# A change to a kernel

A Trainium2 kernel in raw Bass. Each change is traced through the code before it is run; then its result is given, and at the end why.

## The inputs

From the reference program:

~~~python
kernel_name = 'mk_cond_resid_d4_seqx_r4_9d0153'
~~~

The reference program's inputs, by name, type and shape:

~~~text
x: float32 [32, 64, 1024]
itok_B_78_3631: int32 [32]
itok_B_0_15: int32 [32]
itok_B_1_14: int32 [32]
itok_B_2_6: int32 [32]
L0_cond_log_dt: float32 [64]
L0_cond_C: float32 [64, 64, 2]
L0_cond_log_A_real: float32 [64, 64]
L0_cond_A_imag: float32 [64, 64]
L0_cond_D: float32 [64]
L1_cond_weight: float32 [16, 1024, 1024]
L2_cond_weight: float32 [16, 1024, 1024]
L3_cond_W_gate: float32 [2752, 1024]
L3_cond_W_up: float32 [2752, 1024]
L3_cond_W_down: float32 [1024, 2752]
L3_cond_A_gate: float32 [1, 16, 16, 1024]
L3_cond_B_gate: float32 [1, 16, 2752, 16]
L3_cond_A_up: float32 [1, 16, 16, 1024]
L3_cond_B_up: float32 [1, 16, 2752, 16]
L3_cond_A_down: float32 [1, 16, 16, 2752]
L3_cond_B_down: float32 [1, 16, 1024, 16]
~~~

## The kernel

This version passes the check below. Parts that the changes do not touch are left out, as marked.

~~~python
import math
from contextlib import ExitStack
import concourse.bass as bass
from concourse import mybir
F32 = mybir.dt.float32
F32R = mybir.dt.float32r
I32 = mybir.dt.int32
ALU = mybir.AluOpType
ACT = mybir.ActivationFunctionType
P = 128
B, H, L = 32, 64, 1024
LT = L // P
# ... lines 13 to 16 left out
CH = 8
NCHUNK = H // CH
AHEAD = 2
TG = 2
RING = 4
PAIRS = CH // TG
assert PAIRS == RING == 4
WC = 4
WK = LT // 2
# ... lines 26 to 28 left out
SPARE = 3
# ... lines 30 to 32 left out
HALF = FF % P
TILE = 512
NTILE = ROWS // TILE
TB = TILE // H
R = 16
NST = 2
SEQ = B // NST
GR = 4
GS = SEQ // GR
GC = GS * H
KH = LT // 2
OPS_AT = 32768
ROWS_AT = OPS_AT + (18 * TILE + TILE) * 4
SPLIT = 8
GATHERED = SEQ * 3 * 16
TURN = 4
CHUNK_LINKS = 12
assert HALF == P // 2 and ROWS_AT == (B + SPARE) * LT * H * 4
A11, S2, A12, S1, S3, A22, S4 = range(7)
B11, T2, B21, T1, T3, T4, B22 = range(7)
K0, K1 = S3, S4
HI = [6, 0, 8, 1, 12, 10, 4]
# ... lines 55 to 67 stand in the diff
WHOLE_SPANS = ((0, 4 * H), (4 * H, 8 * H), (2 * H, 6 * H))
RANK_ROWS = (((0, 0, 48), (48, 0, 48), (96, 0, 32)),
             ((0, 80, 48), (48, 80, 48), (96, 96, 32)),
             ((0, 48, 32), (32, 48, 32), (64, 32, 64)))
RANK_LOADS = 16 * sum(len(pieces) for pieces in RANK_ROWS)
CHOSEN = (((0, 0, 48), (48, 64, 48), (96, 0, 32)),
          ((0, 16, 48), (48, 80, 48), (96, 32, 32)),
          ((0, 48, 16), (16, 0, 16), (32, 112, 16), (48, 64, 16), (64, 32, 32), (96, 0, 32)))
assert GC == 4 * H and 2 * GC == TILE and TERMS_AT[2] + GC == TERMS
# ... lines 77 to 80 left out
SIDE_AT = {p: sum(SIDES[q] for q in DOWN[:i]) for i, p in enumerate(DOWN)}
ROW_AT = {p: sum(ROWS_OF[q] for q in DOWN[:i]) for i, p in enumerate(DOWN)}
# ... lines 83 to 90 left out
RAWS = 3
BANKS = {"d1": 0, "d5": 4, "d2": 0, "l11": 0, "d6": 4, "d4": 0, "l21": 0, "d7": 4, "d3": 0, "l12": 0, "l22": 4}
NSUM, NTAKE = 4 * GROUPS, 14
# ... lines 94 to 117 left out
def build(nc, ins, out):
    with ExitStack() as ctx:
        sem = lambda name: ctx.enter_context(nc.semaphore(name))
        def sb(stack, name, shape, dt=F32):
            return stack.enter_context(nc.sbuf_tensor(name, shape, dt))
# ... lines 123 to 130 left out
        X = sb(Xs, "X", [P, B + SPARE, LT, H])
        region = nc.sbuf_base
        REGION = 100 * 1024
        with ExitStack() as s:
            toep = sb(s, "toep", [P, RING, TG, L])
            u = sb(s, "u", [P, RING, TG, LT, B])
            urev = sb(s, "urev", [P, RING, TG, LT, B])
# ... lines 138 to 148 left out
            ang = sb(s, "ang", [P, CH, 2 * KB])
            turn = sb(s, "turn", [P, CH, 2 * KB])
            mag = sb(s, "mag", [P, CH, 2 * KB])
            red = sb(s, "red", [P, CH, 2 * KB])
            red2 = sb(s, "red2", [P, CH, KB])
            sin1 = sb(s, "sin1", [P, CH, 2 * KB])
            sin2 = sb(s, "sin2", [P, CH, KB])
            ge = sb(s, "ge", [P, CH, 2 * KB])
            ksb = sb(s, "ksb", [KB, CH, KB])
# ... lines 158 to 160 left out
            seqs = sb(s, "seqs", [2, B])
# ... lines 162 to 169 left out
        with ExitStack() as s:
            sb(s, "below_lmask", [P, 12 * KH * TILE])
            lmask = sb(s, "lmask", [P, LT, B])
        with ExitStack() as s:
            sb(s, "below_masked", [P, (14 * KH + 10) * TILE])
            masked = sb(s, "masked", [P, 2, 2, LT, B])
        with ExitStack() as s:
            parts = [sb(s, f"part{k}", [P, WK, WN], F32R) for k in range(4)]
            rh = sb(s, "rh", [P, LT, 2 * H], F32R)
            rl = sb(s, "rl", [P, LT, 2 * H], F32R)
            prod = sb(s, "prod", [2 * H, L])
            sb(s, "below_parts", [P, 6 * KH * TILE - (nc.sbuf_base - region) // 4])
            parts += [None, None] + [sb(s, f"part{k}", [P, WK, WN], F32R) for k in range(6, 10)]
            wh, wl = ([parts[k] for k in places] for places in (CHUNK_HI, CHUNK_LO))
            sb(s, "gap", [P, (region + REGION - nc.sbuf_base) // 4])
            W = sb(s, "W", [P, WC, WK, WN])
# ... lines 186 to 200 left out
        with placed(0) as s:
# ... lines 202 to 205 left out
            tm = sb(s, "tm", [P, 2, 2, TERMS], F32R)
            tt0 = sb(s, "tt0", [P, 2, TILE], F32R)
            assert nc.sbuf_base <= floor + OPS_AT
        with placed(OPS_AT) as s:
# ... lines 210 to 214 left out
            rows = [sb(s, f"rows{k}", [P, KH, TILE], F32R) for k in range(14)]
# ... lines 216 to 237 left out
        with placed(ROWS_AT - GC * 4, "sel") as s:
# ... lines 239 to 242 left out
        sel = (sel_ends[:, 0], sel_ends[:, 1], sel_rest[:])
# ... lines 244 to 271 left out
        ps = ctx.enter_context(nc.psum_tensor("ps", [P, 8, 512], F32))
# ... lines 273 to 284 left out
        u_in = [sem(f"u_in{i}") for i in range(RING)]
        toep_in = [sem(f"toep_in{i}") for i in range(RING)]
# ... lines 287 to 289 left out
        sin_done = sem("sin_done")
        ge_ready = sem("ge_ready")
        kmm_done = sem("kmm_done")
        k_copied = sem("k_copied")
        k_ready = sem("k_ready")
        k_out = sem("k_out")
# ... lines 296 to 301 stand in the diff
        mask_set = sem("mask_set")
        w_hi = sem("w_hi")
        w_lo = sem("w_lo")
        chunk_done = sem("chunk_done")
        rows_hi = sem("rows_hi")
        rows_cut = sem("rows_cut")
# ... lines 308 to 339 left out
        tm_set = sem("tm_set")
# ... lines 341 to 376 left out
        def bank(i):
            return ps[:, i, :]
        @block.sync
        def _(sp):
# ... lines 381 to 385 left out
            def load_inputs(g, i):
                chans = bass.ds(g * TG, TG)
                sp.dma_start(urev[:, i], ins["urev"][:, chans]).then_inc(u_in[i], 16)
                sp.dma_start(u[:, i], ins["u"][:, chans]).then_inc(u_in[i], 16)
            def load_toeplitz(g, i):
                base = kpad[bass.ds(g * TG, TG), 1:1 + L]
                src = bass.AP(tensor=base.tensor, offset=base.offset, ap=[[1, P], [KPAD, TG], [1, L]])
                sp.dma_start(toep[:, i], src).then_inc(toep_in[i], 16)
            def load_first_toeplitz():
                for e in range(TG):
                    base = kpad[e:e + 1, 1:1 + L]
                    src = bass.AP(tensor=base.tensor, offset=base.offset, ap=[[1, P], [KPAD, 1], [1, L]])
                    sp.dma_start(toep[:, 0, e:e + 1], src).then_inc(first_toep if e == 0 else toep_in[0], 16)
            def reload(c, k):
                q = c * PAIRS + k
                sp.wait_ge(conv_done, q - (RING - 1))
                if k == PAIRS:
                    sp.wait_ge(k_out, c * 16 + 32)
                load_toeplitz(q, k % RING)
                sp.wait_ge(x1_done, q - (RING - 1))
                load_inputs(q, k % RING)
            for q in range(RING):
# ... lines 408 to 410 left out
            for c in range(WC):
# ... lines 412 to 425 left out
            for layer, w in enumerate((ins["w1"], ins["w2"])):
                count = sp.value_load(counts[layer:layer + 1, 0:1], min_val=B // 2, max_val=STEPS)
                with sp.Fori(1 - layer, count) as it:
                    pick = sp.value_load(table[layer:layer + 1, 0, bass.ds(it, 1)],
                                         min_val=0, max_val=NPICK - 1)
                    for c in range(WC):
                        sp.wait_ge(w_lo, (it + before) * WC + (c + 1))
# ... lines 433 to 442 left out
            def load_ranks(st, u):
                for k, pieces in enumerate(RANK_ROWS):
                    for to, at, n in pieces:
                        src = lora_b[st, bass.ds(u, 1), at:at + n].rearrange("a r j w -> (a r) (j w)")
                        sp.dma_start(lraw[to:to + n, k].rearrange("p j c w -> p (j c w)"), src).then_inc(lraw_in, 16)
# ... lines 448 to 453 left out
            def first_loads():
# ... lines 455 to 460 left out
                sp.wait_ge(w_lo, before * WC + 3)
# ... lines 462 to 468 left out
                for k in range(2):
                    part = slice(k * SEQ, (k + 1) * SEQ)
                    sp.dma_start(xs[:, part], X[:, part]).then_inc(x_saved[k], 16)
# ... lines 472 to 493 left out
            def store_acts(st, u):
                rows = HALF if isinstance(u, int) and u == 0 else P
                for j, (act_, ready) in enumerate(((s0, V_ACT0), (s1, V_ACT1))):
                    sp.wait_ge(evict, emptied(st, u, ready))
                    sp.dma_start(acts[st, j, bass.ds(u, 1), 0:rows].rearrange("a p w -> (a p) w"),
                                 act_[0:rows]).then_inc(act_out, 16)
# ... lines 500 to 514 left out
            def load_side(st, n):
                p, g = PANELS[n]
                slot, to = side_in[n % RAWS], side_raw[n % RAWS]
# ... lines 518 to 537 left out
                else:
                    sp.dma_start(to[:, 0:TILE], ins["wd"][0, :, mine]).then_inc(slot, 32)
            def load_row(st, k):
# ... lines 541 to 545 left out
                elif k == 2:
                    sp.wait_ge(unit_step, at_step(st, FT - 1, P3))
                else:
                    sp.wait_ge(row_lo, row_panels(st, k - 2))
                to = row_raw[k % RAWS]
# ... lines 551 to 557 left out
                sp.dma_start(to, src).then_inc(row_in[k % RAWS], 16)
            def load_sums(st, g):
                if g == 0:
                    sp.wait_ge(unit_step, at_step(st, FT - 1, P2))
# ... lines 562 to 619 left out
            end = (NST - 1) * NTAKE
            sp.wait_ge(half_taken, 1)
            sp.dma_start(out[NTILE - 1, :, :, 0:2], resid[1][:, :, 0:2]).then_inc(last_out, 16)
            for ready, o in ((10, 2), (12, 4), (14, 6)):
                mine = slice(o, o + 2)
                sp.wait_ge(taken, end + ready)
# ... lines 626 to 628 left out
        def _(pool):
# ... lines 630 to 656 left out
            def gather_outer(st, s, units=slice(0, FT)):
                one = picked(st, s)
                g, rows = s // GS, slice(s % GS * R, (s % GS + 1) * R)
# ... lines 660 to 665 left out
            def clear(st):
                pool.memset(ahl[HALF:P].rearrange("p j h w -> p (j h w)").bitcast(F32), 0.0).then_inc(cleared, 1)
                pool.wait_ge(cleared, 2 * st + 1)
                pool.memset(tm[:, 1, 1, SPANS[0][1]:WHOLE_SPANS[0][1]].bitcast(F32), 0.0).then_inc(cleared, 1)
# ... lines 670 to 706 left out
            pool.memset(X[:, B:B + SPARE], 0.0).then_inc(consts, 1)
# ... lines 708 to 716 left out
            for s in range(SEQ):
                pool.wait_ge(conv_done, 2 * s + 1)
# ... lines 719 to 729 left out
            pool.tensor_copy(mask[HALF:P, 0:GC], mask[HALF:P, GC:TILE]).then_inc(mask_set, 1)
            pool.wait_ge(mask_set, 4)
            for k, pieces in enumerate(CHOSEN):
                for to, at, n in pieces:
                    last = pool.tensor_copy(sel[k][:, to:to + n], ident[:, at:at + n])
# ... lines 735 to 759 left out
        def _(act):
# ... lines 761 to 770 left out
            def kernel_out(c):
# ... lines 772 to 774 left out
                nc.scalar.activation(ksb[:], ps[0:KB, KBANK, 0:CH * KB].rearrange("a (c b) -> a c b", c=CH),
                                     ACT.Copy).then_inc(k_copied, 1)
                act.wait_ge(k_ready, c + 1)
                dst = kpad[bass.ds(c * CH, CH), P:KPAD].rearrange("c (a b) -> a c b", a=KB)
# ... lines 779 to 781 left out
            with act.Fori(1, NCHUNK) as c:
                sines(c)
                kernel_out(c)
            def cut_chunk(g, c):
                act.wait_ge(w_in[c], (g + 1) * 16)
                act.wait_ge(chunk_done, g * WC + (c + 1))
                nc.scalar.activation(wh[c][:], W[:, c], ACT.Copy).then_inc(w_hi, 1)
            def copy_product(g, o):
                act.wait_ge(chunk_done, g * WC + (o + 3 + WC))
                act.wait_ge(turned, g + 1)
                nc.scalar.activation(prod[:, o * WN:(o + 1) * WN], bank(o), ACT.Copy).then_inc(prod_copied, 1)
# ... lines 793 to 795 left out
            def step_rows_hi(seqs, g, half):
                act.wait_ge(chunk_done, g * WC + (2 * half + 2))
                mine = slice(half * WK, (half + 1) * WK)
                for k, seq in enumerate(seqs):
                    nc.scalar.activation(rh[:, mine, k * H:(k + 1) * H],
                                         X[:, bass.ds(seq, 1), mine].rearrange("p a l h -> p (a l) h"),
                                         ACT.Copy).then_inc(rows_hi, 1)
            def picked_step(it, g):
                cut_chunk(g, 0)
                seqs = places(it)
                act.wait_ge(step_added, g + 1)
                step_rows_hi(seqs, g, 0)
                cut_chunk(g, 1)
                copy_product(g - 1, 0)
                cut_chunk(g, 2)
                copy_product(g - 1, 1)
                step_rows_hi(seqs, g, 1)
                cut_chunk(g, 3)
            act.wait_ge(table_ready, 1)
            act.wait_ge(k_out, NCHUNK * 16)
            base = 0
            for layer in range(2):
                count = act.value_load(counts[layer:layer + 1, 0:1], min_val=B // 2, max_val=STEPS)
                seqs = places(0)
# ... lines 820 to 834 stand in the diff
                if layer == 0:
                    cut_chunk(base, 2)
                cut_chunk(base, 3)
                with act.Fori(1, count) as it:
                    picked_step(it, base + it)
                base = base + count
            last_step = base - 1
            def copy(to, src):
                return nc.scalar.activation(to, src, ACT.Copy)
            def by_rows(op):
                return op.rearrange("p l (b h) -> p b l h", h=H)
            def rows_in(st, j, half):
                b0 = st * SEQ + j * TB
                return X[:, b0:b0 + TB, half * KH:(half + 1) * KH]
            def operand_hi(i, src):
                copy(rows[HI[i]][:], src).then_inc(bop_hi, 1)
            def rows_hi_of(i, j, half):
                copy(by_rows(rows[HI[i]][:]), rows_in(0, j, half)).then_inc(bop_hi, 1)
            def blocks_hi_of(i, j, half):
                for k in range(KH):
                    b0 = j * TB
                    copy(rows[HI[i]][:, k].rearrange("p (b h) -> p b h", h=H),
                         X[:, b0:b0 + TB, half * KH + k]).then_inc(bop_hi, 1)
            def group_hi_of(g):
                act.wait_ge(group_in[g], 16)
                copy(group_hi[g].rearrange("p l (b r) -> p b l r", r=R), graw[:, g]).then_inc(ap_hi, 2)
            def raw_ready(count):
                act.wait_ge(t_raw, count)
            def projection_hi(st, g, half):
# ... lines 864 to 872 left out
                copy(way[:, :, mine], src[:, :, mine]).then_inc(ap_hi, 1)
            def half_unit_hi(st):
                if st == 0:
                    act.wait_ge(ap_lo, 4)
                    to = kop[:, 0], kop[:, 2]
                else:
                    act.wait_ge(panel_done, sides(st, 0))
                    to = oph[:, K0], oph[:, K1]
                act.wait_ge(raw_in[2], st * FT * 16 + 16)
                copy(to[0], raw[:, 2]).then_inc(op_hi, 3)
                act.wait_ge(raw_in[3], st * FT * 16 + 16)
                copy(to[1], raw[:, 3]).then_inc(op_hi, 4)
            def ranks_projected(st, j):
                act.wait_ge(tm_part, st * 2 + j + 1)
                copy(thl[j][0:HALF, 0], sraw[0:HALF, 2 + j])
                copy(thl[j][HALF:P, 1], sraw[HALF:P, 2 + j]).then_inc(tm_hi, 1)
                copy(thl[j][0:HALF, 1], sraw[HALF:P, 2 + j]).then_inc(tt_set, 1)
            def ranks_placed(st, j):
# ... lines 891 to 898 stand in the diff
                if not isinstance(u, int) or u > 0:
                    act.wait_ge(unit_step, at_step(st, u - 1, L12))
                copy(lt[:], lraw[:]).then_inc(lt_hi, 1)
            def down_ranks_hi(st, u, free):
                act.wait_ge(adraw_in, u * 16 + (st * FT * 16 + 16))
                act.wait_ge(unit_step, free)
                copy(adt[:, :, 0:HALF].rearrange("p g (s r) -> p g s r", r=R),
                     adraw[:].rearrange("p (g s) r -> p g s r", g=GR)).then_inc(ad_hi, 1)
            def hi(st, u, i):
# ... lines 908 to 911 left out
                else:
                    k = (S1, S2, S3, S4).index(i)
                    first = isinstance(u, int) and u == 1
                    act.wait_ge(sums, u * 4 + (st * 4 * (FT - 1) - 4 + ((1, 2, 3, 4) if first else (1, 3, 2, 4))[k]))
                    src = sraw[:, k]
                if isinstance(u, int) and u == 1:
                    if i in (K0, K1):
                        act.wait_ge(unit_step, at_step(st, 0, L12))
# ... lines 920 to 923 left out
                copy(oph[:, i], src).then_inc(op_hi, 1)
            def copy_p1(st, u):
                act.wait_ge(unit_step, at_step(st, u, P1))
                if not isinstance(u, int) or u > 1:
                    act.wait_ge(evict, emptied(st, u - 1, V_ACT0))
                copy(up0, bank(BANK_A)).then_inc(p1_copied, 1)
# ... lines 930 to 936 left out
            def act_t0(st, u):
                act.wait_ge(evict, emptied(st, u, V_ACT0))
                act.wait_ge(unit_step, at_step(st, u, AD))
                copy(ahl[:, 0, 0], s0).then_inc(act_hi, 1)
            def act_t1(st, u):
                act.wait_ge(evict, emptied(st, u, V_ACT1))
                copy(ahl[:, 1, 0], s1).then_inc(act_hi, 1)
            def half_unit(st):
# ... lines 945 to 954 left out
                down_ranks_hi(st, 0, at_step(st, 0, AD))
                act.wait_ge(evict, emptied(st, 0, V_ACT0))
                copy(ahl[0:HALF, 0, 0], s0[0:HALF]).then_inc(act_hi, 1)
                act.wait_ge(evict, emptied(st, 0, V_ACT1))
                copy(ahl[0:HALF, 1, 0], s1[0:HALF]).then_inc(act_hi, 1)
# ... lines 960 to 964 left out
            def unit(st, u):
                if not isinstance(u, int):
                    down_ranks_hi(st, u - 1, at_step(st, u - 1, AD))
# ... lines 968 to 986 left out
            def cut_side_hi(st, n):
# ... lines 988 to 993 left out
                if n < 2:
                    act.wait_ge(unit_step, at_step(st, FT - 1, P6 if n == 0 else P5))
# ... lines 996 to 998 left out
                copy(wdh[:, n % 2, 0:width], src[:, 0:width]).then_inc(side_hi, 1)
            def cut_row_hi(st, k):
# ... lines 1001 to 1007 left out
                if k == 0:
                    act.wait_ge(unit_step, at_step(st, FT - 1, P4))
# ... lines 1010 to 1015 left out
                copy(by_block(th[k % 2][:]), src).then_inc(row_hi, 1)
# ... lines 1017 to 1023 left out
            def first_carry(st):
# ... lines 1025 to 1027 left out
                copy(carry, ps[:, 0:4]).then_inc(carried, 1)
# ... lines 1029 to 1055 left out
            def last_unit(st):
                u = FT - 1
                down_ranks_hi(st, u - 1, at_step(st, u - 1, AD))
                cut_side_hi(st, 0)
                gate_t0(st, u)
                down_ranks_hi(st, u, at_step(st, u, AD))
# ... lines 1062 to 1066 left out
                act_t1(st, u)
            def lift_ranks(st):
                act.wait_ge(unit_step, at_step(st, FT, 1))
                for j in range(2):
                    copy(tmp[HALF:P, j], ps[0:HALF, BANK_AD + j]).then_inc(td_lifted, 1)
            group_hi_of(0)
# ... lines 1073 to 1086 stand in the diff
            raw_ready(1)
            operand_hi(T1, rraw[HI[T2]][:])
            nc.scalar.activation(tick[:, 1:2], tick[:, 0:1], ACT.Sigmoid)
            raw_ready(2)
            act.wait_ge(bop_lo, 10)
            operand_hi(T2, rraw[LO[T2]][:])
            act.wait_ge(x_saved[0], 16)
            for st in range(NST):
                if st:
                    act.wait_ge(cleared, 2 * st + 2)
# ... lines 1097 to 1104 stand in the diff
                    ranks_projected(st, 0)
                    act.wait_ge(t4_raw, 1)
                    ranks_hi(st, 0)
                    act.wait_ge(x_saved[1], 16)
                    hi(st, 1, A11)
                    ranks_projected(st, 1)
                    ranks_placed(st, 0)
                    ranks_placed(st, 1)
# ... lines 1113 to 1129 left out
        def _(dve):
# ... lines 1131 to 1151 left out
            V.memset(tick[:, 0:1], 0.0).then_inc(conv_free, RING)
            V.memset(tick[:, 1:2], 0.0).then_inc(w_lo, WC)
# ... lines 1154 to 1157 left out
            link(V.reduce_max(lowest[:, 0:1], lowest[:], axis=mybir.AxisListType.X))
# ... lines 1159 to 1174 left out
            for i, part in enumerate((TWO_PI_1, TWO_PI_2)):
# ... lines 1176 to 1180 left out
            def over_k(a, c, n):
                return a[:, bass.ds(c * CH, CH)].unsqueeze(2).to_broadcast([P, CH, n])
            all_k = kk[:].unsqueeze(1).to_broadcast([P, CH, 2 * KB])
            def phases(c, before=0):
# ... lines 1185 to 1189 left out
                for i, part in enumerate((TWO_PI_1, TWO_PI_2)):
# ... lines 1191 to 1215 left out
            def add_d(c):
                dve.wait_ge(k_copied, c + 1)
                V.tensor_tensor(out=ksb[0:1, :, 0:1], in0=ksb[0:1, :, 0:1],
                                in1=drow[0:1, bass.ds(c * CH, CH)].unsqueeze(2), op=ALU.add).then_inc(k_ready, 1)
            def add_conv(c, i):
                q = c * PAIRS + i
                dve.wait_ge(conv_done, q + 1)
                mi = masked[:, i % 2].rearrange("p e l b -> p e (l b)")
                V.tensor_tensor(out=mi, in0=bank(i % RING).rearrange("p (e w) -> p e w", e=2),
                                in1=lmask[:].rearrange("p l b -> p (l b)").unsqueeze(1)
                                .to_broadcast([P, 2, LT * B]), op=ALU.mult).then_inc(conv_free, 1)
                dve.wait_ge(conv_free, q + (RING + 1))
                V.tensor_tensor(out=X[:, 0:B].rearrange("p b l h -> p h l b")[:, bass.ds(c * CH + 2 * i, 2)],
                                in0=masked[:, i % 2], in1=u[:, i % RING],
                                op=ALU.add).then_inc(x1_done, 1)
# ... lines 1231 to 1268 left out
            tt(lmask[:], lenf[:].unsqueeze(1).to_broadcast([P, LT, B]),
# ... lines 1270 to 1273 left out
            def rank_sequences():
# ... lines 1275 to 1279 left out
                link(V.reduce_sum(rank, pair[:], axis=mybir.AxisListType.X))
                link(V.tensor_scalar(floor, rank, 0.5, -0.25, ALU.mult, ALU.add))
                round_turns(floor)
            def number_steps():
# ... lines 1284 to 1287 left out
                link(V.reduce_sum(step, pair[:], axis=mybir.AxisListType.X))
                tt(step, step, floor, ALU.add)
            def count_steps():
                link(V.reduce_max(found[:, 0, 0:1], step, axis=mybir.AxisListType.X))
# ... lines 1292 to 1296 left out
            def find_members():
                for k in range(2):
                    link(V.reduce_sum(found[:, k], hit[k][:], axis=mybir.AxisListType.X))
                tt(pair[:, 0:STEPS], hit[0][:], over_b(pick, STEPS), ALU.mult)
                link(V.reduce_sum(found[:, 2], pair[:, 0:STEPS], axis=mybir.AxisListType.X))
            def place_members():
                for k in range(2):
                    tt(hit[k][:], hit[k][:], over_b(seqs[:], STEPS), ALU.mult)
                    link(V.reduce_sum(found[:, 3 + k], hit[k][:], axis=mybir.AxisListType.X))
# ... lines 1306 to 1328 left out
            for c in range(LOOPED, NCHUNK - AHEAD):
                one_group(c)
                stages[c - LOOPED]()
            for i in range(PAIRS):
                add_conv(NCHUNK - 2, i)
            dve.wait_ge(table_ready, 1)
            V.memset(tick[:, 2:3], 0.0).then_inc(chunk_done, WC)
            V.memset(tick[:, 7:8], 0.0).then_inc(turned, 1)
            V.memset(tick[:, 5:6], 0.0).then_inc(rows_cut, 2)
            V.memset(tick[:, 4:5], 0.0).then_inc(prod_copied, 3)
            def cut_chunk(g, c):
                dve.wait_ge(w_hi, g * WC + (c + 1))
                V.tensor_tensor(out=wl[c][:], in0=W[:, c], in1=wh[c][:].bitcast(F32),
                                op=ALU.subtract).then_inc(w_lo, 1)
            def places(s, at):
                return [dve.value_load(table[at:at + 1, 1 + k, bass.ds(s, 1)],
                                       min_val=0, max_val=B + SPARE - 1) for k in range(2)]
            count = dve.value_load(counts[0:1, 0:1], min_val=B // 2, max_val=STEPS)
            both = places(0, 0)
# ... lines 1348 to 1356 stand in the diff
                for k, seq in enumerate(both):
                    dve.wait_ge(rows_hi, g * 4 + (2 * half + k + 1))
                    mine = slice(k * H, (k + 1) * H)
                    V.tensor_tensor(out=rl[:, lts, mine],
                                    in0=X[:, bass.ds(seq, 1), lts].rearrange("p a l h -> p (a l) h"),
                                    in1=rh[:, lts, mine].bitcast(F32), op=ALU.subtract).then_inc(rows_cut, 1)
            def turned_rows(seq, k, at, n):
                rows = X[:, bass.ds(seq, 1), at * WK:(at + n) * WK].rearrange("p a l h -> p (a l) h")
                return V.tensor_tensor(out=rows, in0=ps[:, TURN + at:TURN + at + n].rearrange(
                    "p c (l w) -> p (c l) w", w=2 * H)[:, :, k * H:(k + 1) * H], in1=rows, op=ALU.add)
            def add_step(s, g):
                for k, seq in enumerate(places(s, layer)):
# ... lines 1369 to 1371 left out
            def add_last_half(both, at, g):
# ... lines 1373 to 1376 left out
                for k, seq in enumerate(both):
# ... lines 1378 to 1413 left out
            def sub(to, a, b):
                return V.tensor_tensor(out=to, in0=a, in1=b, op=ALU.subtract)
            def add(to, a, b):
                return V.tensor_tensor(out=to, in0=a, in1=b, op=ALU.add)
            def mul(to, a, b):
                return V.tensor_tensor(out=to, in0=a, in1=b, op=ALU.mult)
            def by_rows(op):
                return op.rearrange("p l (b h) -> p b l h", h=H)
            def rows_in(j, half):
                b0 = j * TB
                return X[:, b0:b0 + TB, half * KH:(half + 1) * KH]
            def rows_lo_of(i, j, half, count):
                dve.wait_ge(bop_hi, count)
                sub(by_rows(rows[LO[i]][:]), rows_in(j, half), by_rows(rows[HI[i]][:]).bitcast(F32)).then_inc(bop_lo, 1)
            def block_lo_of(i, j, half, k, count):
                dve.wait_ge(bop_hi, count)
                b0 = j * TB
                one = lambda place: rows[place][:, k].rearrange("p (b h) -> p b h", h=H)
                sub(one(LO[i]), X[:, b0:b0 + TB, half * KH + k], one(HI[i]).bitcast(F32)).then_inc(bop_lo, 1)
            def operand_lo(i, src, count):
                dve.wait_ge(bop_hi, count)
                sub(rows[LO[i]][:], src, rows[HI[i]][:].bitcast(F32)).then_inc(bop_lo, 1)
# ... lines 1436 to 1445 left out
            def half_unit_lo(st):
                to = (kop[:, 0], kop[:, 1], kop[:, 2], kop[:, 3]) if st == 0 else \
                    (oph[:, K0], opl[:, K0], oph[:, K1], opl[:, K1])
                dve.wait_ge(op_hi, cut_count(st, 0, 2))
                sub(to[1], raw[:, 2], to[0].bitcast(F32)).then_inc(op_lo, 3)
                dve.wait_ge(op_hi, cut_count(st, 0, 6))
                sub(to[3], raw[:, 3], to[2].bitcast(F32)).then_inc(op_lo, 4)
            def ranks_part(st, j):
                dve.wait_ge(ap_done, st * 2 * GR + 4 * (j + 1))
                pair = lambda a: a.rearrange("p (g w) -> p g w", g=2)
                mul(pair(sraw[:, 2 + j]), pair(bank(RANK_BANK[j])),
                    mask[:, 0:GC].unsqueeze(1).to_broadcast([P, 2, GC])).then_inc(tm_part, 1)
# ... lines 1458 to 1461 left out
            def ranks_lo(st, u):
                dve.wait_ge(lt_hi, u + (st * FT + 1))
                ends, rest = slice(96, P), slice(HALF, P)
                sub(lt[ends, 0:2], lraw[ends, 0:2], lt[ends, 0:2].bitcast(F32))
                sub(lt[rest, 2], lraw[rest, 2], lt[rest, 2].bitcast(F32)).then_inc(lt_lo, 1)
# ... lines 1467 to 1471 left out
            def add_weights(st, u):
                done = u * 4 + (st * 4 * (FT - 1) - 4)
# ... lines 1474 to 1478 left out
                dve.wait_ge(sums, done + 1)
                sub(sraw[:, 1], sraw[:, 0], raw[:, 0]).then_inc(sums, 1)
                dve.wait_ge(raw_in[1], u * 16 + st * (FT - 1) * 16)
                dve.wait_ge(sums, done + 3)
# ... lines 1483 to 1488 left out
            def v_u2(st, u):
                dve.wait_ge(p1_copied, u + st * (FT - 1))
                dve.wait_ge(unit_step, at_step(st, u, P6))
                add(u2, bank(BANK_B), up0).then_inc(evict, 1)
            def v_g0(st, u):
                dve.wait_ge(unit_step, at_step(st, u, L11))
# ... lines 1495 to 1499 left out
            def v_u4(st, u):
                dve.wait_ge(unit_step, at_step(st, u, P5))
                add(u4, bank(BANK_D), u2).then_inc(evict, 1)
            def v_u3(st, u):
                dve.wait_ge(unit_step, at_step(st, u, P7))
# ... lines 1505 to 1508 left out
            def v_up0(st, u):
                dve.wait_ge(unit_step, at_step(st, u, L21))
                add(up0, bank(BANK_E), u3).then_inc(evict, 1)
            def v_rank1(st, u):
                dve.wait_ge(unit_step, at_step(st, u, L22))
# ... lines 1514 to 1520 left out
            def v_g1(st, u):
                dve.wait_ge(unit_step, at_step(st, u, L12))
# ... lines 1523 to 1532 left out
            def first_sums(st, k):
                done = st * 4 * (FT - 1)
# ... lines 1535 to 1538 left out
                if k == 1:
                    dve.wait_ge(raw_in[0], 16 + st * (FT - 1) * 16)
                    dve.wait_ge(sums, done + 1)
                    sub(sraw[:, 1], sraw[:, 0], raw[:, 0]).then_inc(sums, 1)
                if k == 2:
# ... lines 1544 to 1546 left out
                    dve.wait_ge(sums, done + 2)
# ... lines 1548 to 1673 left out
            def take(st, p, half, j, blocks=range(4)):
                o0, n = blocks[0], len(blocks)
                base = BANKS[p] + o0
                rows = resid[j][:, :, 4 * half + o0:4 * half + o0 + n]
                add(rows, ps[:, base:base + n].rearrange("p o (b h) -> p b o h", h=H), rows).then_inc(taken, 1)
            def add_carry(st, p, ready):
                dve.wait_ge(carried, 3 * st + ready)
                add(carry, ps[:, BANKS[p]:BANKS[p] + 4], carry).then_inc(carried, 1)
            def take_carry(st, ready, half, j):
                dve.wait_ge(carried, 3 * st + ready)
                rows = resid[j][:, :, 4 * half:4 * half + 4]
                add(rows, carry.rearrange("p o (b h) -> p b o h", h=H), rows).then_inc(taken, 1)
# ... lines 1686 to 1724 left out
            def take_first_half(st):
# ... lines 1726 to 1728 left out
                rows = resid[1][:, :, 0:2]
                add(rows, ps[:, base:base + 2].rearrange("p o (b h) -> p b o h", h=H), rows).then_inc(half_taken, 1)
# ... lines 1731 to 1795 left out
            def down_ranks(st):
                blocks = mask[HALF:P, 0:GC].unsqueeze(1).to_broadcast([HALF, 2, GC])
                for j in range(2):
                    dve.wait_ge(td_lifted, 2 * st + j + 1)
                    add(tmp[HALF:P, j], ps[HALF:P, BANK_AD + j], tmp[HALF:P, j]).then_inc(td_added, 1)
# ... lines 1801 to 1804 left out
            dve.wait_ge(w_lo, base * WC + WC)
# ... lines 1806 to 1867 left out
        def _(pe):
            mm = nc.tensor.matmul
            def kernels(c):
# ... lines 1871 to 1873 left out
                for h in range(CH):
                    last = mm(ps[0:KB, KBANK, h * KB:(h + 1) * KB], lhsT=ge[:, h, KB:2 * KB],
                              rhs=ge[:, h, 0:KB], start=True, stop=True)
                last.then_inc(kmm_done, 1)
            def convolve(c, i, first=False):
                pe.wait_ge(u_in[i % RING], (c * (PAIRS // RING) + (i // RING + 1)) * 32)
                if first:
                    pe.wait_ge(first_toep, 16)
                else:
                    pe.wait_ge(toep_in[i % RING], (c * (PAIRS // RING) + (i // RING + 1)) * 16)
                pe.wait_ge(conv_free, c * PAIRS + (i + 1))
                for e in range(TG):
                    if first and e == 1:
                        pe.wait_ge(toep_in[0], 16)
                    rows = urev[:, i % RING, e].rearrange("p l b -> p (l b)")
                    for d in range(LT):
                        n = (LT - d) * B
                        last = mm(ps[:, i % RING, (e + 1) * LT * B - n:(e + 1) * LT * B],
                                  lhsT=toep[:, i % RING, e, d * P:(d + 1) * P], rhs=rows[:, 0:n],
                                  start=d == 0, stop=d == LT - 1)
                last.then_inc(conv_done, 1)
            kernels(0)
            convolve(0, 0, first=True)
            kernels(1)
            for i in range(1, PAIRS):
                convolve(0, i)
            kernels(AHEAD)
            with pe.Fori(1, NCHUNK - AHEAD) as c:
# ... lines 1902 to 1910 stand in the diff
                    pe.wait_ge(w_lo, g * WC + (c + 1 + WC))
                for k in blocks:
                    at = half * WK + k
                    first, end = at == 0, at == LT - 1
                    mm(bank(o), lhsT=rh[:, at], rhs=wh[c][:, k], start=first, stop=False)
                    mm(bank(o), lhsT=rh[:, at], rhs=wl[c][:, k], start=False, stop=False)
                    last = mm(bank(o), lhsT=rl[:, at], rhs=wh[c][:, k], start=False, stop=end)
                if blocks[-1] == WK - 1:
                    last.then_inc(chunk_done, 1)
            def turn_half(o):
                for k in range(WK):
                    last = nc.tensor.transpose(ps[:, TURN + o, k * P:(k + 1) * P],
                                               prod[:, (o * WK + k) * P:(o * WK + k + 1) * P], ident[:])
# ... lines 1924 to 1929 left out
            def first_chunks():
                for o in range(2):
                    pe.wait_ge(w_hi, o + 1)
                    pe.wait_ge(rows_hi, 2)
                    for k in range(WK):
                        mm(bank(o), lhsT=rh[:, k], rhs=wh[o][:, k], start=k == 0, stop=False)
                for o in range(2):
                    pe.wait_ge(w_lo, WC + o + 1)
                    for k in range(WK):
                        mm(bank(o), lhsT=rh[:, k], rhs=wl[o][:, k], start=False, stop=False)
                    pe.wait_ge(rows_cut, 4)
                    for k in range(WK):
                        last = mm(bank(o), lhsT=rl[:, k], rhs=wh[o][:, k], start=False, stop=False)
                    last.then_inc(chunk_done, 1)
# ... lines 1944 to 1953 stand in the diff
                chunk(g, 1)
                pe.wait_ge(rows_cut, g * 4 + 6)
                chunk(g, 2)
                if not last:
                    chunk(g, 3)
                    return
                chunk(g, 3, range(WK - 1))
# ... lines 1961 to 1963 left out
                chunk(g, 3, range(WK - 1, WK))
# ... lines 1965 to 1967 left out
            for layer in range(2):
# ... lines 1969 to 1973 left out
                if layer:
                    picked_step(base, first=True)
# ... lines 1976 to 1979 left out
            def three(to, wh, wl, mh, ml, start, stop):
                mm(to, lhsT=wh, rhs=mh, start=start, stop=False)
                mm(to, lhsT=wh, rhs=ml, start=False, stop=False)
                return mm(to, lhsT=wl, rhs=mh, start=False, stop=stop)
            def row_blocks(to, hi, lo, i, start=False, stop=False, some=range(KH)):
                for k in some:
                    cols = slice(k * P, (k + 1) * P)
                    last = three(to, hi[:, cols], lo[:, cols], rows[HI[i]][:, k], rows[LO[i]][:, k],
                                 start and k == 0, stop and k == KH - 1)
                return last
            def blocks(to, slot, i, start=False, stop=False):
                return row_blocks(to, oph[:, slot], opl[:, slot], i, start, stop)
            def rank_block(g, hi, lo, half, i, k, start=False, stop=False):
                cols = slice(g % 2 * GC, (g % 2 + 1) * GC)
                at = half * KH + k
                return three(ps[:, RANK_BANK[g // 2], cols], hi[:, at], lo[:, at], rows[HI[i]][:, k, cols],
                             rows[LO[i]][:, k, cols], start and g % 2 == 0, stop and g % 2 == 1)
            def project(st, g, half, operands):
                pe.wait_ge(ap_lo, st * 2 * GR + 2 * g + half + 1)
                for n, i in enumerate(operands):
# ... lines 2000 to 2009 left out
            def first_rows():
                def both(first, half, i, k, start=False, stop=False):
                    for g in (first, first + 1):
# ... lines 2013 to 2038 left out
                place_ranks(0, 0)
                row_blocks(bank(BANK_D), kop[:, 2], kop[:, 3], B22, some=range(2))
                place_ranks(0, 1)
                row_blocks(bank(BANK_D), kop[:, 2], kop[:, 3], B22, some=range(2, KH))
            def place_ranks(st, j):
                if st == 0 and j == 0:
# ... lines 2045 to 2058 stand in the diff
                for k, (a, b) in enumerate(WHOLE_SPANS if start else SPANS):
                    at = TERMS_AT[k] - SPANS[k][0]
                    last = mm(ps[:, to, a:b], lhsT=lt[:, k, j, c], rhs=tm[:, j, c, at + a:at + b],
                              start=start and k == 0, stop=stop and k == 2)
                return last
            def half_unit(st):
# ... lines 2065 to 2080 left out
                pe.wait_ge(tm_set, st * 2 + 1)
                add_ranks(BANK_F, 0, 0, False)
                add_ranks(BANK_F, 1, 0, True).then_inc(unit_step, 4)
                pe.wait_ge(tm_set, st * 2 + 2)
# ... lines 2085 to 2087 left out
            def project_down(st, u):
                pe.wait_ge(ad_lo, u + (st * FT + 1))
                pe.wait_ge(evict, emptied(st, u, V_LO1))
                first = isinstance(u, int) and u == 0
                end = isinstance(u, int) and u == FT - 1
                for g in range(GR):
                    j, cols = g // 2, slice(g % 2 * GC, (g % 2 + 1) * GC)
                    to = ps[:, BANK_AD + j, cols]
                    mm(to, lhsT=adt[:, g], rhs=ahl[:, j, 0, cols], start=first and g % 2 == 0, stop=False)
                    last = mm(to, lhsT=adt[:, g], rhs=ahl[:, j, 1, cols], start=False, stop=end and g % 2 == 1)
                last.then_inc(unit_step, 1)
            def unit(st, u):
                first = isinstance(u, int)
                pe.wait_ge(op_lo, cut_count(st, u, A11))
                if not first:
# ... lines 2103 to 2105 left out
                if first and st == 0:
                    pe.wait_ge(bop_lo, 11)
                if not first:
                    pe.wait_ge(evict, emptied(st, u - 1, V_U2))
                blocks(bank(BANK_B), S2, T2, start=True, stop=True).then_inc(unit_step, 1)
                pe.wait_ge(op_lo, cut_count(st, u, A12))
                pe.wait_ge(p1_copied, u + st * (FT - 1))
# ... lines 2113 to 2122 stand in the diff
                if not first:
                    pe.wait_ge(evict, emptied(st, u - 1, V_RANK1))
                blocks(bank(BANK_C), S3, T3, start=True, stop=True).then_inc(unit_step, 1)
                pe.wait_ge(op_lo, cut_count(st, u, A22))
                if first:
                    pe.wait_ge(bop_lo, 13 if st == 0 else 20)
                if not first:
# ... lines 2130 to 2157 left out
            def quarter(st, p, stop):
                n, k = SIDE_AT[p], ROW_AT[p]
                cut_panel(st, n, k)
                for g in range(2):
                    cols = slice(g * GC, (g + 1) * GC)
                    for o in range(4):
                        block = slice(g * TILE + o * P, g * TILE + (o + 1) * P)
                        last = three(ps[:, BANKS[p] + o, cols], wdh[:, n % 2, block], wdl[:, n % 2, block],
# ... lines 2166 to 2175 left out
            def down(st):
                took = st * NTAKE
                pe.wait_ge(evict, emptied(st, FT - 1, V_RANK1))
                product(st, "d1", True, True, other=lambda: project_down(st, FT - 1))
# ... lines 2180 to 2208 left out
def kernel(**inputs):
# ... lines 2210 to 2217 left out
    picked = lambda w: w.reshape(NPICK, 2, WN, 2, WK, P).transpose(0, 3, 1, 5, 4, 2).reshape(
        NPICK, WC, P, WK, WN)
# ... lines 2220 to 2222 left out
    last = np.concatenate([wgu[-1, 0, :, :, :HALF], wgu[-1, 1, :, :, :HALF]], axis=-1)
    quarters = wgu[:-1].reshape(FT - 1, 2, P, 2, KH * P).transpose(0, 1, 3, 2, 4)
    wd = np.pad(f["L3_W_down"], ((0, 0), (0, pad))).reshape(LT, P, FT, P).transpose(2, 3, 0, 1)
    first = lambda a, axis: np.roll(a, 1, axis=axis)
# ... lines 2227 to 2231 left out
    arrays = {
        "u": u,
        "urev": u[::-1],
# ... lines 2235 to 2258 left out
~~~

## The check

Each version is built for the chip and then run in the instruction-level simulator with its race detector on. The run must end, and the outputs must be finite and agree with the reference within bounds. A version can fail by a data race, a semaphore race, a deadlock, NaN or inf, wrong values, a read of memory that it has not written, or a refusal by the build. The simulator fills memory that was never written with NaN and refuses most reads of bytes that still belong to an earlier tile.

## Change 1, to the kernel above

~~~diff
--- before.py
+++ after.py
@@ -55,13 +55,13 @@
 LO = [7, 3, 9, 2, 13, 11, 5]
 CHUNK_HI = [6, 8, 0, 2]
 CHUNK_LO = [7, 9, 1, 3]
-P1, P6, P2, L11, AD, P5, P7, P4, L21, L22, P3, L12 = range(1, 13)
+P1, P6, P2, L11, P5, AD, P7, P4, L21, L22, P3, L12 = range(1, 13)
 USED = (P1, P6, P2, P5, P7, P4, P3)
 (V_U2, V_G0, V_SILU0, V_U4, V_U3, V_UP1, V_UP0, V_ACT0, V_RANK1, V_LO0, V_G1, V_SILU1, V_ACT1,
  V_LO1) = range(1, 15)
 BANK_A, BANK_B, BANK_C, BANK_D, BANK_E, BANK_F, BANK_AD = range(7)
 RANK_BANK = (1, 2)
-PLACE_BANK, PLACE_REST = 6, 4
+PLACE_BANK, PLACE_REST = (6, 1), (4, 0)
 SPANS = ((0, 3 * H), (5 * H, 8 * H), (2 * H, 6 * H))
 TERMS_AT = (0, 4 * H, 7 * H)
 TERMS = 11 * H
@@ -296,6 +296,9 @@
         conv_done = sem("conv_done")
         conv_free = sem("conv_free")
         x1_done = sem("x1_done")
+        last_parts = sem("last_parts")
+        part_masked = sem("part_masked")
+        early_rows = sem("early_rows")
         w_in = [sem(f"w_in{i}") for i in range(WC)]
         table_ready = sem("table_ready")
         ident_set = sem("ident_set")
@@ -820,15 +823,17 @@
                 if layer == 0:
                     cut_chunk(base, 0)
                     cut_chunk(base, 1)
+                    act.wait_ge(x1_done, H // TG - 1)
+                    act.wait_ge(early_rows, 2)
+                    step_rows_hi(seqs, base, 0)
                     act.wait_ge(step_added, 2)
-                    step_rows_hi(seqs, base, 0)
                 else:
                     cut_chunk(base, 0)
                     cut_chunk(base, 1)
                     copy_product(base - 1, 0)
+                    copy_product(base - 1, 1)
                     act.wait_ge(half_added, 1)
                     step_rows_hi(seqs, base, 0)
-                    copy_product(base - 1, 1)
                     cut_chunk(base, 2)
                     act.wait_ge(step_added, base + 2)
                 step_rows_hi(seqs, base, 1)
@@ -891,8 +896,8 @@
                 act.wait_ge(placed_done, st * 2 + j + 1)
                 ends = 3 * H
                 copy(tm[:, j, :, 0:2 * TERMS_AT[1]].rearrange("p c (k w) -> p c k w", k=2)[:, :, :, 0:ends],
-                     ps[:, PLACE_BANK:PLACE_BANK + 2, 0:2 * ends].rearrange("p c (k w) -> p c k w", k=2))
-                copy(tm[:, j, :, TERMS_AT[2]:TERMS], bank(PLACE_REST).rearrange("p (c w) -> p c w", c=2)
+                     ps[:, PLACE_BANK[j]:PLACE_BANK[j] + 2, 0:2 * ends].rearrange("p c (k w) -> p c k w", k=2))
+                copy(tm[:, j, :, TERMS_AT[2]:TERMS], bank(PLACE_REST[j]).rearrange("p (c w) -> p c w", c=2)
                      ).then_inc(tm_set, 1)
             def ranks_hi(st, u):
                 act.wait_ge(lraw_in, ranks_in(st, u))
@@ -1073,14 +1078,13 @@
             act.wait_ge(w_lo, last_step * WC + (WC + 1))
             group_hi_of(1)
             copy_product(last_step, 0)
-            act.wait_ge(w_lo, last_step * WC + (WC + 3))
-            group_hi_of(2)
             copy_product(last_step, 1)
             act.wait_ge(half_added, 2)
             blocks_hi_of(B11, 0, 0)
             act.wait_ge(rows_done, 1)
             blocks_hi_of(B21, 0, 1)
             half_unit_hi(0)
+            group_hi_of(2)
             rows_hi_of(B22, 1, 1)
             act.wait_ge(ap_done, 4)
             group_hi_of(3)
@@ -1097,8 +1101,8 @@
                     ranks_projected(st, 0)
                     ranks_projected(st, 1)
                     ranks_hi(st, 0)
+                    ranks_placed(st, 0)
                     hi(st, 1, A11)
-                    ranks_placed(st, 0)
                     ranks_placed(st, 1)
                 else:
                     act.wait_ge(t3_raw, 1)
@@ -1348,9 +1352,26 @@
             cut_chunk(0, 0)
             add_conv(NCHUNK - 1, 0)
             cut_chunk(0, 1)
-            for i in range(1, PAIRS):
+            for i in range(1, PAIRS - 1):
                 add_conv(NCHUNK - 1, i)
+            def add_last_conv():
+                i = PAIRS - 1
+                chan = (NCHUNK - 1) * CH + 2 * i
+                for n, (e, first, end) in enumerate(((0, 0, LT), (1, 0, WK), (1, WK, LT))):
+                    if first:
+                        dve.wait_ge(conv_done, H // TG)
+                    else:
+                        dve.wait_ge(last_parts, n + 1)
+                    done = bank(i % RING).rearrange("p (e l b) -> p e l b", e=TG, l=LT)[:, e, first:end]
+                    V.tensor_tensor(out=masked[:, i % 2, e, first:end], in0=done, in1=lmask[:, first:end],
+                                    op=ALU.mult).then_inc(part_masked, 1)
+                    dve.wait_ge(part_masked, n + 1)
+                    V.tensor_tensor(out=X[:, 0:B].rearrange("p b l h -> p h l b")[:, chan + e, first:end],
+                                    in0=masked[:, i % 2, e, first:end], in1=u[:, i % RING, e, first:end],
+                                    op=ALU.add).then_inc(x1_done if first else early_rows, 1)
+            add_last_conv()
             dve.wait_ge(x1_done, H // TG)
+            dve.wait_ge(early_rows, 2)
             V.memset(tick[:, 3:4], 0.0).then_inc(step_added, 2)
             def step_rows_lo(both, g, half):
                 lts = slice(half * WK, (half + 1) * WK)
@@ -1902,9 +1923,24 @@
                 for i in range(PAIRS):
                     convolve(c, i)
                 kernels(c + AHEAD)
+            def convolve_last(c, i):
+                pe.wait_ge(u_in[i % RING], (c * (PAIRS // RING) + (i // RING + 1)) * 32)
+                pe.wait_ge(toep_in[i % RING], (c * (PAIRS // RING) + (i // RING + 1)) * 16)
+                pe.wait_ge(conv_free, c * PAIRS + (i + 1))
+                for e, first, end in ((0, 0, LT), (1, 0, WK), (1, WK, LT)):
+                    rows = urev[:, i % RING, e].rearrange("p l b -> p (l b)")
+                    to = ps[:, i % RING, e * LT * B:(e + 1) * LT * B]
+                    for d in range(end):
+                        l = max(first, d)
+                        last = mm(to[:, l * B:end * B], lhsT=toep[:, i % RING, e, d * P:(d + 1) * P],
+                                  rhs=rows[:, (l - d) * B:(end - d) * B], start=d == 0, stop=d == end - 1)
+                    last.then_inc(conv_done if first else last_parts, 1)
             for c in range(NCHUNK - AHEAD, NCHUNK):
                 for i in range(PAIRS):
-                    convolve(c, i)
+                    if c == NCHUNK - 1 and i == PAIRS - 1:
+                        convolve_last(c, i)
+                    else:
+                        convolve(c, i)
             def chunk(g, c, blocks=range(WK)):
                 half, o = c // 2, c % 2
                 if blocks[0] == 0:
@@ -1944,10 +1980,23 @@
                 pe.wait_ge(rows_cut, 6)
                 chunk(0, 2)
                 chunk(0, 3)
+            def high_rows_chunk(g):
+                pe.wait_ge(w_lo, g * WC + (1 + WC))
+                pe.wait_ge(rows_hi, g * 4 + 2)
+                for k in range(WK):
+                    mm(bank(0), lhsT=rh[:, k], rhs=wh[0][:, k], start=k == 0, stop=False)
+                    mm(bank(0), lhsT=rh[:, k], rhs=wl[0][:, k], start=False, stop=False)
+                pe.wait_ge(rows_cut, g * 4 + 4)
+                for k in range(WK):
+                    last = mm(bank(0), lhsT=rl[:, k], rhs=wh[0][:, k], start=False, stop=False)
+                last.then_inc(chunk_done, 1)
             def picked_step(g, first=False, last=False):
-                pe.wait_ge(rows_cut, g * 4 + 4)
                 pe.wait_ge(prod_copied, g * 2 + 2)
-                chunk(g, 0)
+                if first:
+                    high_rows_chunk(g)
+                else:
+                    pe.wait_ge(rows_cut, g * 4 + 4)
+                    chunk(g, 0)
                 if not first:
                     turn_product(g - 1)
                 pe.wait_ge(prod_copied, g * 2 + 3)
@@ -2045,14 +2094,12 @@
                     pe.wait_ge(sel_set, 1)
                 pe.wait_ge(tt_set, st * 2 + j + 1)
                 pe.wait_ge(tt_lo, st * 2 + j + 1)
-                if j:
-                    pe.wait_ge(tm_set, st * 2 + 1)
                 ends, rest = 3 * H, 6 * H
                 for c in range(2):
                     src = thl[j][:, c]
-                    mm(ps[:, PLACE_BANK + c, 0:ends], lhsT=sel[0], rhs=src[:, SPANS[0][0]:SPANS[0][1]], start=True, stop=True)
-                    mm(ps[:, PLACE_BANK + c, ends:rest], lhsT=sel[1], rhs=src[:, SPANS[1][0]:SPANS[1][1]], start=True, stop=True)
-                    last = mm(ps[:, PLACE_REST, c * GC:(c + 1) * GC], lhsT=sel[2], rhs=src[:, SPANS[2][0]:SPANS[2][1]],
+                    mm(ps[:, PLACE_BANK[j] + c, 0:ends], lhsT=sel[0], rhs=src[:, SPANS[0][0]:SPANS[0][1]], start=True, stop=True)
+                    mm(ps[:, PLACE_BANK[j] + c, ends:rest], lhsT=sel[1], rhs=src[:, SPANS[1][0]:SPANS[1][1]], start=True, stop=True)
+                    last = mm(ps[:, PLACE_REST[j], c * GC:(c + 1) * GC], lhsT=sel[2], rhs=src[:, SPANS[2][0]:SPANS[2][1]],
                               start=True, stop=True)
                 last.then_inc(placed_done, 1)
             def add_ranks(to, c, j, stop, start=False):
@@ -2113,10 +2160,10 @@
                 blocks(bank(BANK_A), A12, B21, start=True).then_inc(unit_step, 1)
                 pe.wait_ge(lt_lo, u + (st * FT + 1))
                 add_ranks(BANK_A, 0, 0, True).then_inc(unit_step, 1)
-                project_down(st, u - 1)
                 pe.wait_ge(op_lo, cut_count(st, u, S1))
                 pe.wait_ge(evict, emptied(st, u - 1, V_ACT1 if first else V_UP1))
                 blocks(bank(BANK_D), S1, T1, start=True, stop=True).then_inc(unit_step, 1)
+                project_down(st, u - 1)
                 pe.wait_ge(op_lo, cut_count(st, u, S3))
                 if first and st == 0:
                     pe.wait_ge(bop_lo, 12)
~~~

### Trace

1. Hunks in order.
- Constants: `P5` becomes 5 and `AD` 6. `PLACE_BANK` is (6, 1) and `PLACE_REST` is (4, 0), indexed by j.
- Three new semaphores: `last_parts`, `part_masked`, `early_rows`.
- ACT layer start: `step_rows_hi(seqs, base, 0)` runs before `step_added`. In layer 1, `copy_product(base - 1, 1)` moves up.
- `ranks_placed` and `place_ranks` use per-j banks, and the `tm_set` wait for j=1 goes.
- `group_hi_of(2)` moves behind `half_unit_hi(0)`, and its `w_lo` wait goes.
- `ranks_placed(st, 0)` moves before `hi(st, 1, A11)`.
- DVE: `add_last_conv` replaces the last `add_conv`, on bank 3.
- PE: `convolve_last` on bank 3, and `high_rows_chunk` on bank 0.
- `project_down(st, u - 1)` moves behind the S1/T1 block.

2. P5/AD numbering. PE now increments in the order P2, L11, P5, AD, matching 3, 4, 5, 6. `act_t0` waits AD by name before it rewrites `ahl`, and `down_ranks_hi` takes its AD value as `free`. Does P5 need anything behind AD(u)? It waits on `op_lo` for S1 and on an eviction of u-1. The printed AD(u) waits, in `act_t0` and `down_ranks_hi`, concern unit u's activations and the next `adt`. No cycle is visible. In the half unit, a wait of 6 lies beyond the printed increment of 4; the remaining increments are left out, but the same unit is also waited at L12 = 12. No fault shown.

3. Place banks. j=0 writes banks 6, 7, 4; j=1 writes 1, 2, 0. Are banks 1 and 2 still being read as `RANK_BANK`? `place_ranks(st, 1)` waits `tt_set` at 2st+2. That follows `tm_part` 2st+2 on ACT, which DVE increments after reading both rank banks. Unit 1 rewrites banks 0, 1, 2 only after the half unit's `pe.wait_ge(tm_set, st * 2 + 2)`, set by ACT's second placed copy. The takes that free bank 0 in the second pass are left out. The removed wait guarded the shared banks, which are now separate.

4. Moved ACT work. Before `group_hi_of(2)`, ACT waits for `half_added` 2, `rows_done` 1 and `ap_lo` 4. At two `ap_lo` counts per group, 4 is groups 0 and 1 only. Whether DVE cuts group 2 before producing `half_added` stands in left-out lines, so it stays open. Likewise the DVE order of `tt_lo` against A11 in the `if st` branch.

5. Early `step_rows_hi` in layer 0. It needs X blocks 0 to 3 in all channels. `x1_done` 31 covers channels 0 to 61. `early_rows` 2 covers channel 62 fully and channel 63 for blocks 0 to 3. What does the write to `rh` overlay? `toep` takes 4·2·1024·4 = 32768 bytes, and `u` 8192 bytes from 32768 in four slots of 2048. Four parts of 8192 (WN = 512) end at 32768, so `rh` half 0 takes 32768 to 34816, which is `u` slot 0. Its last reader is `add_conv(7, 0)`, finished by `x1_done` 31. The last part reads slot 3, from 38912, and PE reads `urev` from 40960. That overlay is clean.

6. `high_rows_chunk(base)`. Bank 0 is free at `prod_copied` 2g+2: the initial 3 plus 2(g-1) plus 1. High rows wait on `rows_hi` 4g+2, `wl[0]` on `w_lo` g·4+5, and `rl` on `rows_cut` 4g+4. The sum is chunk 0's three products over four k blocks, with one start, and `chunk_done` rises by one. The moved `copy_product(base - 1, 1)` needs `chunk_done` 4·base+4 and `turned` base, neither of which waits on later ACT work. This holds.

7. `convolve_last(7, 3)` arithmetic. Entry wait: `conv_free` 32, equal to 4 + 28, so bank 3's earlier pair q=27 has been read.
- Part (0, 0, 8): d=0 writes blocks 0..7 with start; d=7 writes block 7 with stop; then `last_parts` 1.
- Part (1, 0, 4): d=0 writes blocks 0..3, d=3 block 3; then `last_parts` 2.
- Part (1, 4, 8): d=0 writes blocks 4..7 from u-blocks 4..7, d=4 writes 4..7 from 0..3, d=7 writes block 7; then `conv_done` 32.

Each output block l gets d = 0..l, as before. A later start clears bits of finished columns and not their data, as the Trainium skill's PSUM page states, so values are right. `conv_free` stops at 35; no printed wait needs 36.

8. Who touches bank 3 while these parts run? Each e is LT·B = 256 fp32 columns, so both e share one 512-column bank. PE signals `last_parts` 1 and goes straight on to part two, writing `ps[:, 3, 256:384]`, with no wait between parts. DVE, on `dve.wait_ge(last_parts, n + 1)` with n=0, reads `bank(3)` columns 0..255 over all 128 partitions. Does any semaphore place that read before or after part two's matmuls? `part_masked` is awaited only by DVE, and PE waits for nothing inside `for e, first, end`. So nothing orders them. The same happens at n=1: DVE reads columns 256..383 after `last_parts` 2 while PE writes 384..511 for part three.

9. Are disjoint columns enough? The Trainium skill's PSUM page says no: a TensorE write and a VectorE read on one bank and one quadrant at once raise `PSUM_COLLISION`, disjoint columns included, and the guard must be by bank and quadrant. All quadrants are in use. The old path read bank 3 only after `conv_done` q+1, when PE was finished with it. Could timing separate them? DVE has `add_conv(7, 2)` left before it, while part one is eight fp32 matmul instructions. DVE then is likely already waiting and starts exactly as part two begins; even otherwise the order is unenforced.

10. Further use of the two engines. `part_masked` 1, 2, 3 has one incrementer and exact waits, so no semaphore race. The final `dve.wait_ge(x1_done, H // TG)` reaches 32, since part three increments `x1_done`. `masked[:, 1]` was last read by `add_conv(7, 1)`, and `add_conv(7, 2)` waits on `conv_free` for the increment of its own DVE multiply, which lies behind that read. `add_conv` relied on the same kind of wait. No deadlock here.

11. Weighing. Values, counts and overlays close. The standing fault is DVE reading bank 3 in the last convolution while PE still writes that bank, with only column separation. It comes in the first phase, before the moved rank and group work whose DVE order is unseen. The forecast is a PSUM bank conflict; the remaining doubt is whether the detector judges by bank or by address.

Verdict before the run: it fails with a data race (chance of passing: 35 in 100).

### Result

The version failed with a data race.

~~~text
PsumBankConflict: PSUM bank conflict (core 0): DVE READ(ps) and the earlier PE WRITE(ps) both use PSUM bank 3, partitions 0-31, and nothing orders them: the earlier instruction is PE instruction #578 and engine DVE is only synchronized with PE instructions through #568.
Prior Instruction I-8047 :  PE Matmult out=[dt.float32@ps_set+1952:[[4096, 128], [1, 96]]] in=[dt.float32@urev_set+1792:[[2048, 128], [1, 96]], dt.float32@toep_set+7808:[[8192, 128], [1, 128]]] start_tensor_calc=False stop_tensor_calc=False tile_size=(128, 128) tile_position=(0, 0) 
Current Instruction I-5885 : DVE TensorTensor wait:S[last_parts]>=1 out=[dt.float32@masked_set+512:[[1024, 128], [1, 256]]] in=[dt.float32@ps_set+1536:[[4096, 128], [1, 256]], dt.float32@lmask_set:[[256, 128], [1, 256]]] op=AluOpType.mult  update:S[part_masked]++1
~~~

## Trying a fix

Steps 8 and 9 found it. PE #578 is the d=5 matmul of part (1, 0 to 4)'s neighbour range in bank 3: its output at 1952 is column 416, 96 wide, so it belongs to part (1, 4, 8). The DVE read at 1536 covers columns 0 to 255 after `last_parts` 1. Each part needs its own bank.

~~~diff
--- before.py
+++ after.py
@@ -63,4 +63,5 @@
 RANK_BANK = (1, 2)
 PLACE_BANK, PLACE_REST = (6, 1), (4, 0)
+LAST_BANKS = (3, 5, 6)
 SPANS = ((0, 3 * H), (5 * H, 8 * H), (2 * H, 6 * H))
 TERMS_AT = (0, 4 * H, 7 * H)
@@ -1363,5 +1364,5 @@
                     else:
                         dve.wait_ge(last_parts, n + 1)
-                    done = bank(i % RING).rearrange("p (e l b) -> p e l b", e=TG, l=LT)[:, e, first:end]
+                    done = bank(LAST_BANKS[n]).rearrange("p (e l b) -> p e l b", e=TG, l=LT)[:, e, first:end]
                     V.tensor_tensor(out=masked[:, i % 2, e, first:end], in0=done, in1=lmask[:, first:end],
                                     op=ALU.mult).then_inc(part_masked, 1)
@@ -1928,7 +1929,7 @@
                 pe.wait_ge(toep_in[i % RING], (c * (PAIRS // RING) + (i // RING + 1)) * 16)
                 pe.wait_ge(conv_free, c * PAIRS + (i + 1))
-                for e, first, end in ((0, 0, LT), (1, 0, WK), (1, WK, LT)):
+                for n, (e, first, end) in enumerate(((0, 0, LT), (1, 0, WK), (1, WK, LT))):
                     rows = urev[:, i % RING, e].rearrange("p l b -> p (l b)")
-                    to = ps[:, i % RING, e * LT * B:(e + 1) * LT * B]
+                    to = ps[:, LAST_BANKS[n], e * LT * B:(e + 1) * LT * B]
                     for d in range(end):
                         l = max(first, d)
~~~

Parts now go to banks 3, 5 and 6, so DVE reads one while PE writes another. Bank 3 is covered by `conv_free` 32. Should `KBANK` be 5 or 6, its last ACT read precedes `k_out` 128, hence the last `toep_in`. Turns reach bank 5 only after `rows_cut`, behind the DVE reads. The early read of X and the moved `group_hi_of(2)`, whose DVE order is unseen, may still hide a second fault. Chance of passing: 57 in 100.

The patched version passed the check.

The run confirms that banks 3, 5 and 6 remove the conflict, and the check found no second fault; the patched version was not run on a chip. The patch cures the fault and keeps the early hand-over, at the price of two more banks. The remarks on `KBANK` and the turns rest partly on left-out lines. The moved hunks were not tested alone.

## Why change 1 failed

The deciding rule is on the Trainium skill's PSUM page: a TensorE write and a VectorE access to one bank and quadrant must be ordered, whatever their columns. In the kernel before the change, DVE read the last pair only after its `conv_done`, when PE had finished with the bank.

On a chip, an overlap in time raises `PSUM_COLLISION` and can return wrong data to the reader. Whether this pair overlaps there is not run.

The trace in hindsight. The forecast before the run was right, and steps 8 and 9 decided it: no wait between parts, and a guard needed by bank.

Step 9's "starts exactly as part two begins" does not fit the reported pair, whose earlier write belongs to part three. DVE was therefore likely later than assumed, and the order was still unenforced.

The result settles step 11's doubt: the checker judged by bank, since the columns do not meet. Steps 3 and 4 rested partly on left-out DVE lines. The patched version keeps those moves and passes, so the run bears them out in the simulator only.

To carry over. When a PSUM result is handed over in parts so that VectorE can start before TensorE finishes, check that the parts still being written lie in another bank or quadrant, or that TensorE waits for the read before it writes on; disjoint columns of one bank do not separate the two engines.
